# A change to a kernel

A Trainium2 kernel in Tile. Each change is traced through the code before it is run; then its result is given, and at the end why.

## The inputs

From the reference program:

~~~python
kernel_name = 'mk_adj_preln_d1_adj_256_c98efe'
def setup_inputs(seed: int = 0):
    np.random.seed(seed)
    _w = jnp.asarray
    def _rec_inputs():
        import jax
        import jax.numpy as jnp
        _gk = jax.random.key(seed)
        x = 7.22e-05 + 1 * jax.random.normal(jax.random.fold_in(_gk, 1), (32, 512, 256), jnp.float32)
        _w = (1.0 + jnp.arange(512, dtype=jnp.float32)) ** -0.5
        _w = _w / _w.mean()
        _pij = jnp.clip(0.0625 * _w[:, None] * _w[None, :], 0.0, 1.0)
        _a = jax.random.uniform(jax.random.fold_in(_gk, 2), (32, 512, 512)) < _pij
        _a = jnp.logical_or(_a, jnp.swapaxes(_a, -1, -2))
        _a = jnp.logical_or(_a, jnp.eye(512, dtype=bool))
        _af = _a.astype(jnp.float32)
        adj = _af
        return x, adj
    x, adj = _rec_inputs()
    def _L0_gnn_setup():
        import jax, jax.numpy as jnp
        import numpy as np
        from jax import lax
        DIM = 256
        EPS = 1e-05
        def _bn(h, g, b, m, v):
            scale = g / jnp.sqrt(v + EPS)
            return h * scale[None, :, None] + (b - m * scale)[None, :, None]
        def _conv1d(h, w, pad):
            return lax.conv_general_dilated(h, w, window_strides=(1,), padding=[(pad, pad)], dimension_numbers=('NCH', 'OIH', 'NCH'))
        key = jax.random.key(seed)
        ks = jax.random.split(key, 16)
        bs, n, d = (16, 2048, DIM)
        s = 0.05
        return {'x': jax.random.normal(ks[0], (bs, n, d), jnp.float32), 'mask': jnp.ones((bs, n, n), jnp.float32), 'w_se': jax.random.normal(ks[1], (3, d), jnp.float32) * s, 'b_se': jnp.zeros((3,), jnp.float32), 'conv1_w': jax.random.normal(ks[2], (d, d, 1), jnp.float32) * s, 'bn1_g': jnp.ones((d,), jnp.float32), 'bn1_b': jnp.zeros((d,), jnp.float32), 'bn1_m': jnp.zeros((d,), jnp.float32), 'bn1_v': jnp.ones((d,), jnp.float32), 'conv2_w': jax.random.normal(ks[3], (d, d, 17), jnp.float32) * s, 'bn2_g': jnp.ones((d,), jnp.float32), 'bn2_b': jnp.zeros((d,), jnp.float32), 'bn2_m': jnp.zeros((d,), jnp.float32), 'bn2_v': jnp.ones((d,), jnp.float32), 'w_msg': jax.random.normal(ks[4], (d, d), jnp.float32) * s, 'b_msg': jnp.zeros((d,), jnp.float32), 'w_ih': jax.random.normal(ks[5], (3 * d, 2 * d), jnp.float32) * s, 'b_ih': jnp.zeros((3 * d,), jnp.float32), 'w_hh': jax.random.normal(ks[6], (3 * d, d), jnp.float32) * s, 'b_hh': jnp.zeros((3 * d,), jnp.float32)}
    _L0_gnn_all = _L0_gnn_setup()
    _L0_gnn_in = {k: v for k, v in _L0_gnn_all.items() if k in ('w_se', 'b_se', 'conv1_w', 'bn1_g', 'bn1_b', 'bn1_m', 'bn1_v', 'conv2_w', 'bn2_g', 'bn2_b', 'bn2_m', 'bn2_v', 'w_msg', 'b_msg', 'w_ih', 'b_ih', 'w_hh', 'b_hh', )}
    del _L0_gnn_all
    return {
        "x": x,
        "adj": adj,
        "L0_gnn_w_se": _L0_gnn_in["w_se"],
        "L0_gnn_b_se": _L0_gnn_in["b_se"],
        "L0_gnn_conv1_w": _L0_gnn_in["conv1_w"],
        "L0_gnn_bn1_g": _L0_gnn_in["bn1_g"],
        "L0_gnn_bn1_b": _L0_gnn_in["bn1_b"],
        "L0_gnn_bn1_m": _L0_gnn_in["bn1_m"],
        "L0_gnn_bn1_v": _L0_gnn_in["bn1_v"],
        "L0_gnn_conv2_w": _L0_gnn_in["conv2_w"],
        "L0_gnn_bn2_g": _L0_gnn_in["bn2_g"],
        "L0_gnn_bn2_b": _L0_gnn_in["bn2_b"],
        "L0_gnn_bn2_m": _L0_gnn_in["bn2_m"],
        "L0_gnn_bn2_v": _L0_gnn_in["bn2_v"],
        "L0_gnn_w_msg": _L0_gnn_in["w_msg"],
        "L0_gnn_b_msg": _L0_gnn_in["b_msg"],
        "L0_gnn_w_ih": _L0_gnn_in["w_ih"],
        "L0_gnn_b_ih": _L0_gnn_in["b_ih"],
        "L0_gnn_w_hh": _L0_gnn_in["w_hh"],
        "L0_gnn_b_hh": _L0_gnn_in["b_hh"],
    }
~~~

## The kernel

This version passes the check below. Parts that the changes do not touch are left out, as marked.

~~~python
from contextlib import ExitStack
import concourse.bass as bass
import concourse.tile as tile
from concourse import mybir
from concourse.masks import make_identity
from concourse._compat import with_exitstack
F32 = mybir.dt.float32
AF = mybir.ActivationFunctionType
ALU = mybir.AluOpType
PSUM = bass.MemoryType.PSUM
P = 128
EPS = 1e-5
# ... lines 13 to 24 left out
from itertools import islice
G = 4
U = 29
Q = 18
STARTS = (0, 116, 252, 388, 523, 658, 793, 928)
NG = len(STARTS) - 1
UG = max(j - i for i, j in zip(STARTS, STARTS[1:]))
PER = (STARTS[-1] - STARTS[1]) / (NG - 1) / U
# ... lines 33 to 38 stand in the diff
def kernel_body(
    ctx: ExitStack,
    tc: tile.TileContext,
    x: bass.AP,
    adj: bass.AP,
# ... lines 44 to 50 left out
    w_ih: bass.AP,
    w_hh: bass.AP,
    out: bass.AP,
):
    nc = tc.nc
    B, N, D = x.shape
    NT = N // P
    ND = D // P
# ... lines 59 to 62 left out
    const = ctx.enter_context(tc.tile_pool(name="const", bufs=1))
    front = ctx.enter_context(tc.tile_pool(name="front", bufs=2))
    cv = ctx.enter_context(tc.tile_pool(name="cv", bufs=1))
    dram = ctx.enter_context(tc.tile_pool(name="dram", bufs=1, space=bass.MemoryType.DRAM))
    acc = ctx.enter_context(tc.tile_pool(name="acc", bufs=3, space=PSUM))
# ... lines 68 to 71 left out
    late = None
    now = 5.0
    LAG = 0.6
# ... lines 75 to 91 left out
    def matmul(ps, lhsT, rhs, **more):
        nonlocal now
        now += max(0.223, 0.005 + elements(ps) / 600.0)
        nc.tensor.matmul(ps, lhsT, rhs, **more)
# ... lines 96 to 100 left out
        for _ in range(n):
# ... lines 102 to 108 left out
    def later(t, f):
        LATER.append((t, f))
        LATER.sort(key=lambda e: e[0])
    def settle():
        while LATER:
            LATER.pop(0)[1]()
# ... lines 115 to 125 left out
    XS, HT, HB, HR, HR_AT, HG, XN, XR = {}, {}, {}, {}, {}, {}, {}, {}
# ... lines 127 to 133 left out
    def fetch(b, xs=None):
        XS[b] = front.tile([P, NT, D], F32, name="x_sb", bufs=2) if xs is None else xs
        step = NT // 2 if b == 0 else NT
# ... lines 137 to 148 left out
            HR[b] = front.tile([P, ND, N], F32, name="hT", bufs=2)
            nc.sync.dma_start(HR[b], HD[b])
            HR_AT[b] = now + 8.0
    def load_graph(b):
        if b < B and b not in HG and begun > b:
            settle_stores()
            HG[b] = front.tile([P, ND, N], F32, name="hTg", bufs=1)
            nc.sync.dma_start(HG[b], HD[b])
    def load_gates(b):
        if b >= B or b in HB:
            return
        settle_stores()
        HB[b] = late.tile([P, ND, N], F32, name="hTb", bufs=2)
        nc.sync.dma_start(HB[b], HD[b])
        HB_AT[b] = now + 8.0
    def load_conv(b):
        if b < B and b not in XC and evacuated.get(b, 1e9) <= now:
            XC[b] = late.tile([P, ND, N], F32, name="xconv", bufs=2)
            nc.sync.dma_start(XC[b], CD[b])
            XC_AT[b] = now + 7.0
    def residual(b):
        if b not in XC or b in RES or now < max(XC_AT.get(b, 1e9), HB_AT.get(b, 1e9)):
            return
        dve.tensor_tensor(XC[b], XC[b], HB[b], op=ALU.add)
        RES[b] = 1e9
        def relu():
            act.activation(XC[b], XC[b], AF.Relu)
            RES[b] = act.free + LAG
        later(dve.free + 0.3, relu)
    def load_sums(b, d):
        if b < B and (b, d) not in XN:
# ... lines 180 to 185 stand in the diff
    nc.sync.dma_start(vec, vecs)
    w1 = const.tile([P, ND, D], F32)
    nc.sync.dma_start(w1, conv1_w)
    prep_ctx = ExitStack()
    prep = prep_ctx.enter_context(tc.tile_pool(name="prep", bufs=1))
    wraw = prep.tile([P, ND, 2, 3, 3, D], F32)
    nc.gpsimd.memset(wraw[:, :, 0, 0, 0, :], 0.0)
    wflat = wraw.rearrange("p i a b c o -> p i (a b c) o")
    wmsg = const.tile([P, ND, D + 3], F32)
    bmsg = const.tile([P, D + 3], F32)
# ... lines 196 to 199 left out
    def rsqrt(dst, var):
        n = dst.shape[-1]
        t = front.tile([P, 4], F32, name="veps")
        dve.tensor_scalar(t[:, :n], var, EPS, None, op0=ALU.add)
        nc.gpsimd.tensor_tensor(dst, t[:, :n], mhalf[:, :n], op=ALU.pow)
    def bn_affine(name):
# ... lines 206 to 215 stand in the diff
    h1 = const.tile([P, Q * RV], F32)
    def input_of(g):
        return h1[:, : Q * sizes(g)[3]].rearrange("p (q i v) -> p q i v", q=Q, i=ND)
    def zeros(g):
        at = input_of(g)
        for b in range(B + 1):
            v = U * b - STARTS[g]
            if 0 <= v <= sizes(g)[0]:
                nc.gpsimd.memset(at[:, : Q if v == sizes(g)[0] else LEAD, :, v : v + 1], 0.0)
                if v > 0:
                    nc.gpsimd.memset(at[:, Q - 1 : Q, :, v - 1 : v], 0.0)
    zeros(0)
    class Graphs:
        def __init__(self):
            self.masks, self.asked = {}, 0
            self.aug = front.tile([P, NT, 5], F32, name="aug", bufs=1)
            self.augr = front.tile([P, NT, 4, 32], F32, name="augr", bufs=1)
            self.augl = front.tile([P, NT, 32], F32, name="augl", bufs=1)
# ... lines 234 to 236 left out
            self.left = front.tile([P, P], F32, name="left", bufs=1)
            self.right = front.tile([P, N], F32, name="right", bufs=1)
        def ask(self, more):
            for k in range(self.asked, min(self.asked + more, NT * B)):
                b, c = k // NT, k % NT
                m = self.masks[b, c] = front.tile([P, N], F32, name="m_sb", bufs=4)
# ... lines 243 to 245 left out
                for g in range(P // 32 if b >= TURNED else 0):
                    at = c * P + 32 * g
# ... lines 248 to 253 left out
    def norm(b):
# ... lines 255 to 259 left out
        step = NT // 2 if b == 0 else NT
# ... lines 261 to 291 left out
            HT[b] = front.tile([P, ND, N], F32, name="hT", bufs=2)
        ps = bank()
# ... lines 294 to 299 left out
    def conv1(g, b, o):
        hT = HT[b] if g == 0 else HR[b]
        v0, at = U * b - STARTS[g], input_of(g)
        first, last = max(0, -v0), min(U, sizes(g)[0] - v0)
        n0 = Q * first - LEAD if first else 0
        n1 = Q * last + LEAD if last < U else N
        ps = bank()
# ... lines 307 to 311 left out
        parts = [
# ... lines 313 to 326 left out
    def fives(src, n, rv, new, again=None):
        flat = src.rearrange("p q e -> p (q e)")
        def get(k, some=n):
            return src[:, k : k + 3 * some - 2 : 3, :]
        def sub(dst, a, b):
            some = n if a < 3 else n - 1
            dve.tensor_tensor(dst[:, :some, :], get(a, some), get(b, some), op=ALU.subtract)
            if a > 2:
                at = [src[:, 3 * n - 3 + b, :], flat[:, (b - 3) * rv + 1 : (b - 2) * rv + 1]]
                dve.tensor_tensor(
                    dst[:, some, :], flat[:, (a - 3) * rv + 1 : (a - 2) * rv + 1], at[b > 2],
                    op=ALU.subtract,
                )
        def less2(dst, a, b):
            dve.scalar_tensor_tensor(dst, a, -2.0, b, op0=ALU.mult, op1=ALU.add)
        d1 = new()
        sub(d1, 3, 1)
        yield d1
        t = new()
        sub(t, 2, 0)
        yield None
        less2(t, t, d1)
        yield t
        if not again:
            t = new()
        sub(t, 4, 2)
        yield None
        less2(t, d1, t)
        yield t
        f2 = new()
        sub(f2, 3, 2)
        yield None
        t = new()
        sub(t, 2, 1)
        yield None
        less2(t, t, f2)
        yield t
        less2(f2, get(1), f2)
        yield f2
    def phases(name, n, rv, bufs):
        t = cv.tile([P, n * RV], F32, name=name, bufs=bufs)
        return t[:, : n * rv].rearrange("p (q e) -> p q e", e=rv)
    def operands(g):
        rv = sizes(g)[3]
        h = h1[:, : Q * rv].rearrange("p (q e) -> p q e", q=Q)
# ... lines 372 to 378 stand in the diff
        d02 = bass.AP(d0.tensor, d0.offset, [d0.ap[0], (1, 2), (1, rv)])
        dve.tensor_tensor(
            xd, d02, x2[:, 1:2, :].to_broadcast([P, 2, rv]), op=ALU.subtract
        )
        return xd
    WD = [dram.tile([P, 3, ND, D], F32, name=f"wd{n}") for n in range(25)]
    def taps_of(get, new, inplace):
        t = new()
        dve.scalar_tensor_tensor(t, get(1), 2.0, get(0), op0=ALU.mult, op1=ALU.add)
        dve.scalar_tensor_tensor(t, get(2), 4.0, t, op0=ALU.mult, op1=ALU.add)
        yield t
        yield get(0)
        yield get(2)
        t = new()
        dve.tensor_tensor(t, get(0), get(1), op=ALU.subtract)
        dve.tensor_tensor(t, t, get(2), op=ALU.add)
        yield t
        s = t if inplace else new()
# ... lines 397 to 403 stand in the diff
        taken += 1
        return cv.tile([P, ND, D], F32, name="w", bufs=RING)
    def weights_first():
        outer = [
            taps_of(
                lambda k, i=i: wraw[:, i, :, :, k, :],
                lambda i=i: prep.tile([P, 2, 3, D], F32, name=f"g{i}", bufs=1),
# ... lines 411 to 414 left out
        for j1 in ORDER:
            g = []
            for o in outer:
                g.append(next(o))
                yield 0.0
            inner = [
                taps_of(
                    lambda k, i=i: g[i][:, :, k, :],
                    lambda i=i: prep.tile([P, 2, D], F32, name=f"gg{i}", bufs=2),
# ... lines 424 to 477 left out
    def summed(g):
        nonlocal read
        y = None
        _, nh, nz, _ = sizes(g)
        def columns(name, **more):
            return cv.tile([P, NZ], F32, name=name, **more)[:, :nz]
        def add(dst, a, b, op=ALU.add):
            SUMS.append((sums_at, lambda: dve.tensor_tensor(dst, a, b, op=op)))
# ... lines 486 to 504 left out
        for j1 in ORDER:
# ... lines 506 to 525 left out
            add(n2, n1, n2, ALU.subtract)
            more(n1, n1, 2.0, n2, ALU.subtract)
            add(zends, zends, n1[:, None, :].to_broadcast([P, 2, nz]))
            more(z[:, 1, :], n3, 2.0, n2)
            read = summed_to + len(SUMS)
            if j1 == 3:
                def first(z=z):
                    nonlocal y
                    y = cv.tile([P, 9 * NZ], F32, name="y")[:, : 9 * nz].rearrange("p (e f n) -> p e f n", e=3, f=3)
                    for f in range(3):
                        later(dve.free + 0.1, lambda f=f: act.activation(
                            y[:, :, f], z, AF.Copy, scale=float(1 << f)
                        ))
                SUMS.append((None, first))
            elif j1 in (0, 4):
                onto(j1 // 2, z)
            else:
                for f in range(3):
                    onto(f, z, ALU.subtract if (f, j1) == (1, 2) else ALU.add)
        SUMS.append((sums_at, lambda: EVAC.extend(
            (dve.free + 0.3, y, g, b, o) for b in batches(g) for o in range(ND)
        )))
        yield
    EVAC, PARTS = [], []
    def batches(g):
# ... lines 551 to 557 stand in the diff
        v0 = U * b - STARTS[g]
        first, last = max(0, -v0), min(U, nu - v0)
        c = o * nu + v0 + first
        ys = y.rearrange("p e f (h n) -> p (e f) h n", h=2)
        if g == 0 and b < 2:
            if o == 0:
                XC[b] = late.tile([P, ND, N], F32, name="xconv", bufs=2)
            full = N // Q
            for dst, src in (
                (XC[b][:, o, : Q * full].rearrange("p (u h k) -> p k h u", h=2, k=9), ys[:, :, :, c : c + full]),
                (XC[b][:, o, Q * full :], ys[:, : N - Q * full, 0, c + full]),
            ):
                act.activation(
                    dst, src, AF.Identity, bias=bn2_sh[:, o : o + 1], scale=bn2_sc[:, o : o + 1]
                )
# ... lines 573 to 579 stand in the diff
            AF.Identity, bias=bn2_sh[:, o : o + 1], scale=bn2_sc[:, o : o + 1],
        )
        act.free += 0.7
        PARTS.append(act.free + 5.0)
        n0, n1 = Q * first, min(Q * last, N)
        later(act.free + 0.4, lambda: nc.gpsimd.dma_start(CD[b][:, o, n0:n1], part[:, : n1 - n0]))
# ... lines 586 to 593 stand in the diff
    wide = in_product = exp_waits = False
    pair = None
    freed, made, made_at, bank_at = -1, 0, 0.0, 0.0
    def all_operands():
        for g in range(NG):
            yield from operands(g)
    xs = all_operands()
    def operand_some():
        nonlocal freed
        if len(X2) >= min(at_product + 1 + AHEAD, 25 * NG) or len(X2) >= 25 * made:
# ... lines 604 to 607 left out
        if got is not None:
            X2.append(got)
            X_AT.append(dve.free + LAG)
            if len(X2) % 25 == 21:
                freed = len(X2) // 25
        return True
# ... lines 614 to 620 stand in the diff
    def convolution():
        nonlocal at_product, cps, wide, in_product, pair
        def product(ps, *terms, clear=(True, True)):
            for o in range(ND):
                pairs = [
                    (w[k][:, i, o * P : (o + 1) * P], t[:, at + i * (nu + 1) : at + i * (nu + 1) + nu])
                    for k, t, at in terms
                    for i in range(ND)
                ]
                for n, (lhsT, rhs) in enumerate(pairs):
                    matmul(
                        ps[:, o * nu : (o + 1) * nu], lhsT, rhs,
                        start=(n == 0 and clear[o]), stop=(n == len(pairs) - 1),
                        skip_group_check=True,
                    )
        done = None
        def hand():
            nonlocal done, in_product
            in_product = False
            if done is not None:
                got, done = done, None
                sums.send(got)
        for g in range(NG):
            sums = summed(g)
            next(sums)
            nu, nh, nz, rv = sizes(g)
# ... lines 647 to 652 left out
            for n in range(25):
                at_product = m = 25 * g + n
# ... lines 655 to 675 left out
                w, x2 = WS[m], X2[m]
                if g == 0:
                    ps = cps.tile([P, N], F32, name="ps_c")[:, :nz]
                    d0, d1, d2 = (x2[:, 0, :], 0), (x2[:, 1, :], 0), (x2[:, 0, :], 1)
# ... lines 680 to 683 left out
                else:
                    in_product = True
                    ps = [bank_[:, :nh] for bank_ in pair]
                    if n == LONE:
                        for k in range(2):
                            product(ps[k], (1, x2[:, 1 - k, :], k), clear=(True, False))
                    else:
                        product(ps[0], (2, x2[:, 1, :], 0), clear=(True, False))
                        act.activation(ps[1], ps[0], AF.Copy)
                        yield act.free + LAG
                        load_weights(W_BASE[m] + 1)
                        for k in range(2):
                            product(ps[k], (k, XD[m][:, k, :], 0), clear=(False, False))
                        del XD[m]
                WS[m] = X2[m] = None
                done = ps if g > 0 else [ps]
                if g > 0:
                    later(now + 0.3, hand)
                at_product = m + 1
                yield now
                if g > 0:
# ... lines 705 to 718 stand in the diff
        dve.tensor_tensor(msg[:, c, :], ps[:, :D], bmsg[:, :D], op=ALU.add)
        dve.tensor_tensor(gr.aug[:, c, :3], ps[:, D:], bmsg[:, D:], op=ALU.add)
        if c % 2:
            m = msg[:, c - 1 : c + 1, :]
# ... lines 723 to 729 stand in the diff
        dve.tensor_scalar(augl[:, :, 3:4], aug[:, :, 4:5], -1.0, None, op0=ALU.mult)
        dve.tensor_copy(
            gr.augr[:, :, :, :5], aug[:, :, None, :].to_broadcast([P, NT, 4, 5])
        )
    def factors_t():
        settle_stores()
        ps = bank()
        turn(ps[:, :P], gr.augl.rearrange("p c k -> p (c k)"))
        act.activation(gr.left, ps[:, :P], AF.Copy)
        ps = bank()
        for c in range(NT):
            turn(ps[:, c * P : (c + 1) * P], gr.augr[:, c].rearrange("p r k -> p (r k)"))
        act.activation(gr.right, ps, AF.Copy)
    def kernel_exp(at):
        nonlocal now, bank_at, exp_waits
        exp_waits = False
        if not wide:
            extra = acc.tile([P, N], F32, name="ps_acc")
# ... lines 748 to 750 left out
        for c in range(NT):
            k = slice(32 * c, 32 * c + 5)
# ... lines 753 to 759 left out
    def masked(b, at, c):
        if (b, c) not in gr.masks:
            gr.ask(NT * b + c + 1 - gr.asked)
        if b < TURNED:
            m, ps = gr.masks.pop((b, c)), bank()
            for k in range(NT):
                turn(ps[:, k * P : (k + 1) * P], m[:, k * P : (k + 1) * P])
            part = at[:, :, c * P : (c + 1) * P]
            dve.tensor_tensor(part, ps.rearrange("p (k n) -> p k n", k=NT), part, op=ALU.mult)
            later(now + 1.0, lambda: gr.ask(1))
            return
        dve.transpose(gr.right, gr.masks.pop((b, c)))
        if c > 0:
            gr.ask(1)
        dve.tensor_tensor(at[:, c, :], gr.right, at[:, c, :], op=ALU.mult)
    def gather(b, msg, at, d):
        ps = bank()
        matmul_sum(ps, [(msg[:, c, d * P : (d + 1) * P], at[:, c, :]) for c in range(NT)])
        sums = gr.right if d == 0 else at[:, 0, :]
        act.activation(sums, ps, AF.Copy)
# ... lines 780 to 782 left out
    def blocks(t, rows, o):
        for g in range(P // 32):
            at = o * P + 32 * g
            nc.sync.dma_start(
                t[32 * g : 32 * g + 32, :].rearrange("i (k j) -> i k j", j=32),
                rows[:, :, at : at + 32],
# ... lines 789 to 795 stand in the diff
        if b >= TURNED:
            yield lambda: b not in NORMS
            yield NORM_AT[b]
            xs = XS.pop(b)
            nc.gpsimd.dma_start(XD_[b].rearrange("(c p) d -> p c d", p=P), xs)
# ... lines 801 to 806 left out
            HT[b] = front.tile([P, ND, N], F32, name="hT", bufs=2)
# ... lines 808 to 815 left out
            if b + 2 < B:
                later(now + 2.0, lambda: load(b + 2))
# ... lines 818 to 838 left out
    def graph(b):
        nonlocal told, exp_waits
# ... lines 841 to 844 left out
        elif b not in HG:
# ... lines 846 to 848 left out
        for c in range(NT):
# ... lines 850 to 853 left out
        yield dve.free + LAG
        load_graph(b + 1)
        factors_t()
        yield act.free + LAG
        settle_stores()
        at = front.tile([P, NT, N], F32, name="at", bufs=1)
# ... lines 860 to 863 left out
        kernel_exp(at)
        yield act.free + 0.3
        for n in range(NT):
            masked(b, at, n)
            if n < NT - 1:
                yield dve.free - 0.2
        settle()
        yield dve.free + LAG
        for d in range(ND):
            gather(b, msg, at, d)
            if d == 0 and b >= TURNED:
# ... lines 875 to 889 stand in the diff
        x_in = []
        def cols(o, g):
            return slice(g * D + o * P, g * D + (o + 1) * P)
        def products(ps, o, g, ks, then=None, of=None, clear=True):
            sources = ((whh, 0), (wih, 0), (wih, ND))
            of = of or ks
            for k in ks:
                w, at = sources[k]
                for i in range(ND):
                    matmul(
                        ps, w[:, at + i, cols(o, g)], hT[:, i, :] if k == 0 else x_in[2 * k - 2 + i],
                        start=(clear and k == of[0] and i == 0), stop=(k == of[-1] and i == ND - 1),
                        skip_group_check=True,
                    )
                if k == ks[-1] and then is not None:
                    then()
                if k == 2 and o == ND - 1 and g == 2:
                    for d in range(ND):
# ... lines 908 to 919 stand in the diff
                dve.transpose(r[:, s], z[:, s])
# ... lines 921 to 932 stand in the diff
            return b == B - 1 and o == ND - 1
# ... lines 934 to 940 stand in the diff
            dve.scalar_tensor_tensor(y, turned, 0.5, y, op0=ALU.mult, op1=ALU.add)
        def store(y, o, s):
            for g in range(P // 32):
                at = slice(32 * g, 32 * g + 32)
                dst = OB[b][:, s.start // 32 : s.stop // 32, o * P + 32 * g : o * P + 32 * g + 32]
                src = y[at, s].rearrange("i (k j) -> i k j", j=32)
                if is_last(o):
# ... lines 948 to 971 stand in the diff
                    )
                    hidden_at = dve.free + 0.3
            def reset_later(ps_h, s=slice(0, N)):
                halves.append((ps_h, s))
# ... lines 976 to 1017 stand in the diff
                reset_hidden()
                yield hidden_at
# ... lines 1020 to 1026 stand in the diff
                    matmul(
                        ps[:, s], wih[:, j, cols(o, 2)], x_in[j][:, s],
                        start=False, stop=(j == 2 * ND - 1), skip_group_check=True,
                    )
# ... lines 1031 to 1036 stand in the diff
            return False
        if EVAC if SUMS[0][0] is None else SUMS[0][0] > max(now, dve.free) + 0.1:
            return False
        sum_all(summed_to + 1)
        return True
# ... lines 1042 to 1046 left out
    def background():
        nonlocal turn_of
        if norm_ahead():
            return True
        near = at_product + 2
        first = [(len(WS), prepare_some), (len(X2), operand_some)]
        for n, some in sorted(first, key=lambda e: e[0]):
# ... lines 1054 to 1057 left out
        for m in range(max(25, at_product), min(len(WS), 50)):
# ... lines 1059 to 1061 left out
        for _ in range(3):
# ... lines 1063 to 1066 left out
    def fill():
        while LATER and LATER[0][0] <= now:
            LATER.pop(0)[1]()
        if EVAC:
            evacuate()
        for b in (gating, gating + 1):
            if b in HB:
# ... lines 1074 to 1079 stand in the diff
        for b in range(B):
            yield from graph(b)
    def all_begins():
        for b in range(G, B):
            yield lambda: b in XS and not rows_wait
            yield from begin(b)
    rows_wait = turning = False
    def all_rows():
        nonlocal rows_wait
        for b in range(G):
            yield from begin(b)
            yield act.free + LAG
            yield from rows(0, b)
        for g in range(1, NG):
            for b in batches(g):
                yield lambda: (
                    freed >= g - 1 and begun > b and not turning and at_product >= 25 * g - 4
# ... lines 1097 to 1101 left out
                if b + 1 in batches(g) and b + 1 < begun:
                    later(now + 2.5, lambda b=b: load_row(b + 1))
                yield HR_AT[b]
                yield from rows(g, b)
# ... lines 1106 to 1121 left out
    unused, waits = acc.tile([P, N], F32, name="ps_acc"), 0
    keep_warm(16)
    load(0)
    while 0 in NORMS:
# ... lines 1126 to 1143 left out
    for b in (2, 3):
        at = (b - 2) * NT * D
# ... lines 1146 to 1154 left out
    while streams:
        names = [k for k in streams if hold[k] is None or hold[k]()]
        able = [k for k in names if ready[k] <= now]
        if not able:
# ... lines 1159 to 1161 left out
            if waits % 4 == 3 and not HB:
# ... lines 1163 to 1186 left out
def kernel(**inputs):
# ... lines 1188 to 1192 left out
    given = {k: _np.asarray(v) for k, v in inputs.items()}
# ... lines 1194 to 1209 left out
    for name, a in sent.items():
        a = _np.ascontiguousarray(a)
        arrays[f"in_{name}_dram"] = a
        args.append(nc.dram_tensor(f"in_{name}_dram", a.shape, _mybir.dt.from_np(a.dtype), kind="ExternalInput").ap())
    shape, dtype = _OUT
    args.append(nc.dram_tensor("out_0_dram", shape, _mybir.dt.from_np(_np.dtype(dtype)), kind="ExternalOutput").ap())
# ... lines 1216 to 1219 left out
~~~

## The check

Each version is built for the chip and then run in the instruction-level simulator with its race detector on. The run must end, and the outputs must be finite and agree with the reference within bounds. A version can fail by a data race, a semaphore race, a deadlock, NaN or inf, wrong values, a read of memory that it has not written, or a refusal by the build. The simulator fills memory that was never written with NaN and refuses most reads of bytes that still belong to an earlier tile. Tile gives a tile its slot at its first write; tiles of one tag take their slots in the order in which the code first writes them, while other ready work may be reordered; a deadlock over slots is found when the kernel is built.

## Change 1, to the kernel above

~~~diff
--- before.py
+++ after.py
@@ -33,6 +33,7 @@
 TURNED = 8
 LEAD = 9
 LONE = 6
+HALF = 256
 ORDER = (3, 0, 4, 2, 1)
 GSCALE = (0.5, -0.5, -1.0 / 6.0, 1.0 / 6.0, 1.0)
 @with_exitstack
@@ -180,6 +181,7 @@
             settle_stores()
             XN[b, d] = late.tile([P, N], F32, name="xnb", bufs=2)
             nc.sync.dma_start(XN[b, d], ND_[b, d])
+            XN_AT[b] = now + 6.0
     fetch(0)
     fetch(1)
     vec = const.tile([P, _NCOL], F32)
@@ -206,10 +208,10 @@
         g, bb, m, v = (vec[:, _COL[f"{name}_{k}"] : _COL[f"{name}_{k}"] + ND] for k in "gbmv")
         sc = const.tile([P, ND], F32, name=f"{name}_scale")
         sh = const.tile([P, ND], F32, name=f"{name}_shift")
-        rs = front.tile([P, ND], F32, name="bn_rs")
+        rs = front.tile([P, ND], F32, name="bn_rs", bufs=1)
         rsqrt(rs, v)
         dve.tensor_tensor(sc, g, rs, op=ALU.mult)
-        t = front.tile([P, ND], F32, name="bn_t")
+        t = front.tile([P, ND], F32, name="bn_t", bufs=1)
         dve.tensor_tensor(t, m, sc, op=ALU.mult)
         dve.tensor_tensor(sh, bb, t, op=ALU.subtract)
         return sc, sh
@@ -372,7 +374,7 @@
         for x1 in fives(h, 6, rv, lambda: phases("x1", 6, rv, 2), again=True):
             yield None
             if x1 is not None:
-                yield from fives(x1, 2, rv, lambda: phases("x2", 2, rv, 7))
+                yield from fives(x1, 2, rv, lambda: phases("x2", 2, rv, 6))
     def ends(x2, rv):
         xd = phases("xd", 2, rv, 2)
         d0 = x2[:, 0, :]
@@ -397,7 +399,9 @@
         dve.scalar_tensor_tensor(s, get(1), 2.0, t, op0=ALU.mult, op1=ALU.add)
         yield s
     WS, W_AT = [], []
-    RING = 9
+    RING = 6
+    PLAIN = 7
+    FIRST_FAST = 1
     W_BASE, taken = [], 0
     def new_w():
         nonlocal taken
@@ -551,7 +555,7 @@
         return range(STARTS[g] // U, (STARTS[g + 1] - 1) // U + 1)
     def evacuate():
         t, y, g, b, o = EVAC[0]
-        if now < t or act.free > now + 0.9 or len(PARTS) > 2 and now < PARTS[-3]:
+        if now < t or act.free > now + 0.9 or len(PARTS) > 1 and now < PARTS[-2]:
             return False
         EVAC.pop(0)
         nu, nh, _, _ = sizes(g)
@@ -573,7 +577,7 @@
             if o == ND - 1:
                 evacuated[b] = XC_AT[b] = act.free + 0.7 + LAG
             return True
-        part = late.tile([P, Q * U], F32, name="part", bufs=3)[:, : Q * (last - first)]
+        part = late.tile([P, Q * U], F32, name="part", bufs=2)[:, : Q * (last - first)]
         act.activation(
             part.rearrange("p (u h k) -> p k h u", h=2, k=9),
             ys[:, :, :, c : c + last - first],
@@ -586,8 +590,8 @@
         if o == ND - 1 and last == U:
             evacuated[b] = PARTS[-1]
         return True
-    AHEAD = 4
-    HB_AT, gating = {}, 0
+    AHEAD, SOON = 3, -1
+    HB_AT, XN_AT, gating = {}, {}, 0
     XC, XC_AT, RES, evacuated = {}, {}, {}, {}
     X2, X_AT, XD = [], [], {}
     at_product = 0
@@ -614,7 +618,7 @@
     prepare, prepare_at = weights_first(), 26.0
     def prepare_some():
         nonlocal prepare_at
-        if len(WS) >= 25 or len(WS) >= at_product + 5 or now < prepare_at:
+        if len(WS) >= 25 or len(WS) >= at_product + 3 or now < prepare_at:
             return False
         prepare_at = next(prepare)
         return True
@@ -705,14 +709,53 @@
                     yield lambda: done is None
             hand()
     def late_pools():
-        nonlocal late, wih, whh
+        nonlocal late, wih, whh, wsum, tsum
         prep_ctx.close()
         late = ctx.enter_context(tc.tile_pool(name="late", bufs=1))
         whh = late.tile([P, ND, 3 * D], F32, name="whh")
         wih = late.tile([P, 2 * ND, 3 * D], F32, name="wih")
         nc.sync.dma_start(whh, w_hh)
         nc.sync.dma_start(wih, w_ih)
-    wih = whh = None
+        wsum = late.tile([P, 2, 3, D], F32, name="wsum")
+        tsum = [
+            [late.tile([P, n, HALF], F32, name=f"t{k}_{j}") for j, n in enumerate((2, 1, 1))]
+            for k in range(2)
+        ]
+    wih = whh = wsum = tsum = None
+    def weight_sums():
+        for k, w in enumerate((whh, wih)):
+            a11, a12 = w[:, 0, :D], w[:, 1, :D]
+            a21, a22 = w[:, 0, D : 2 * D], w[:, 1, D : 2 * D]
+            s1, s2, s4 = (wsum[:, k, j, :] for j in range(3))
+            dve.tensor_tensor(s1, a21, a22, op=ALU.add)
+            dve.tensor_tensor(s2, s1, a11, op=ALU.subtract)
+            dve.tensor_tensor(s4, a12, s2, op=ALU.subtract)
+            dve.tensor_tensor(a21, a11, a21, op=ALU.subtract)
+    OPEN, NEW, NEW_DONE, NEW_B, MIXED = 0, [], [], [FIRST_FAST], [0, 0]
+    UPDATED, LEFT = [0, 0], [0]
+    T_AT, T_STEP = {}, {}
+    sums_free = [FIRST_FAST, FIRST_FAST]
+    def data_sums(b):
+        step = T_STEP.get(b, 0)
+        if step == 6 or b >= B - PLAIN or sums_free[step > 3] != b:
+            return
+        n, k = divmod(step, 2)
+        if (RES if k else HB_AT).get(b, 1e9) > now:
+            return
+        t = XC[b] if k else HB[b]
+        t13, t2, t4 = tsum[k]
+        if n == 0:
+            dve.tensor_tensor(
+                t13, t[:, :, HALF:], t[:, 0, :].rearrange("p (h n) -> p h n", h=2),
+                op=ALU.subtract,
+            )
+        elif n == 1:
+            dve.tensor_tensor(t2[:, 0], t[:, 1, HALF:], t13[:, 0], op=ALU.subtract)
+        else:
+            dve.tensor_tensor(t4[:, 0], t[:, 1, :HALF], t2[:, 0], op=ALU.subtract)
+        T_STEP[b] = step + 1
+        if k == 1:
+            T_AT[b, n] = dve.free + 0.3
     def messages(b, msg, c):
         ps = bank()[:, : D + 3]
         matmul_sum(ps, [(HG[b][:, i, c * P : (c + 1) * P], wmsg[:, i, :]) for i in range(ND)])
@@ -723,7 +766,7 @@
             later(dve.free + 0.3, lambda: act.activation(m, m, AF.Relu))
     def factors():
         aug, augl = gr.aug, gr.augl
-        sq = front.tile([P, NT, 3], F32, name="sq")
+        sq = front.tile([P, NT, 3], F32, name="sq", bufs=1)
         dve.tensor_tensor(sq, aug[:, :, :3], aug[:, :, :3], op=ALU.mult)
         dve.tensor_reduce(aug[:, :, 4:5], sq, axis=mybir.AxisListType.X, op=ALU.add)
         dve.tensor_scalar(augl[:, :, :3], aug[:, :, :3], 2.0, None, op0=ALU.mult)
@@ -789,7 +832,7 @@
             )
     def load_res(b, o):
         if (b, o) not in XR:
-            XR[b, o] = late.tile([P, Q * U], F32, name="part", bufs=3)[:, :N]
+            XR[b, o] = late.tile([P, Q * U], F32, name="part", bufs=2)[:, :N]
             blocks(XR[b, o], XB[b], o)
     def begin(b):
         nonlocal begun, turning
@@ -875,15 +918,16 @@
                 gr.ask(1)
             yield now
     def gates(b):
-        nonlocal gating
+        nonlocal gating, OPEN
         load_gates(b)
         gating = b
         if b < B - 1:
             nc.sync.dma_start(out[b], x[b])
         else:
             nc.sync.dma_start(out[b][:, :P], x[b][:, :P])
-        load_sums(b, 0)
-        load_sums(b, 1)
+        if not NEW:
+            load_sums(b, 0)
+            load_sums(b, 1)
         if b == 0:
             yield now + 8.0
         hT = HB[b]
@@ -908,12 +952,14 @@
                         later(now + 2.0, lambda d=d: load_sums(b + 1, d))
                 yield now
         def mix_next(r, ps_n, z, o, s):
+            MIXED[0] += 1
             act.activation(
                 r[:, s], ps_n[:, s], AF.Tanh,
                 bias=vec[:, _COL["b_ih"] + 2 * ND + o : _COL["b_ih"] + 2 * ND + o + 1],
             )
             later(act.free + 0.3, lambda: mix_last(r, z, o, s))
         def mix_last(r, z, o, s):
+            LEFT[0] += 1
             if is_last(o):
                 y = XR[b, o]
                 dve.tensor_tensor(z[:, s], z[:, s], r[:, s], op=ALU.mult)
@@ -921,12 +967,14 @@
                 dve.tensor_tensor(y[:, s], r[:, s], y[:, s], op=ALU.add)
                 later(dve.free + 0.4, lambda: store(y, o, s))
                 return
-            t = late.tile([P, N], F32, name="o_sb", bufs=2)
+            t = late.tile([P, N], F32, name="o_sb", bufs=1)
             dve.tensor_tensor(t, hT[:, o, :], r, op=ALU.subtract)
             dve.scalar_tensor_tensor(t, z, 1.0, t, op0=ALU.add, op1=ALU.mult)
             dve.scalar_tensor_tensor(r, t, 0.5, r, op0=ALU.mult, op1=ALU.add)
             later(dve.free, lambda: leave(r, t, o))
         def leave(r, t, o):
+            nonlocal OPEN
+            OPEN -= 1
             dve.transpose(t, r)
             later(dve.free + 0.4, lambda: store(t, o, slice(0, N)))
         def is_last(o):
@@ -934,7 +982,8 @@
         def mix_ahead(z, o):
             load_res(b, o)
             y = XR[b, o]
-            zh, turned = (late.tile([P, Q * U], F32, name="part", bufs=3)[:, :N] for _ in range(2))
+            zh = late.tile([P, Q * U], F32, name="part", bufs=2)[:, :N]
+            turned = late.tile([P, N], F32, name="o_sb", bufs=1)
             dve.scalar_tensor_tensor(zh, z, 1.0, hT[:, o, :], op0=ALU.add, op1=ALU.mult)
             dve.tensor_scalar(z, z, -0.5, 0.5, op0=ALU.mult, op1=ALU.add)
             dve.transpose(turned, zh)
@@ -948,24 +997,53 @@
                     (nc.scalar if g % 2 else nc.sync).dma_start(dst, src)
                 else:
                     nc.gpsimd.dma_start(dst, src, accum_op=ALU.add)
-        for o in range(ND):
+        fast = FIRST_FAST <= b < B - PLAIN
+        if b == B - PLAIN:
+            for w, at in ((whh, w_hh), (wih, w_ih)):
+                nc.sync.dma_start(w[:, 0, D : 2 * D], at[:, 0, D : 2 * D])
+        def some_new(n):
+            if not NEW:
+                return
+            yield now
+            hidden, at, then, last = NEW_DONE[0]
+            hidden()
+            if at() == 0.0:
+                settle()
+                hidden()
+            yield at()
+            while NEW and n > 0:
+                NEW.pop(0)()
+                n -= 1
+                if last and len(NEW) == 2:
+                    for d in range(ND):
+                        later(now + 0.5, lambda d=d: load_sums(NEW_B[0] + 1, d))
+                if not NEW:
+                    NEW_DONE.pop()
+                    then()
+                    if last:
+                        NEW_B[0] += 1
+                yield now
+        def unit(o):
             r = z = None
             def reset():
                 nonlocal r
-                settle()
                 if is_last(o):
                     load_res(b, o)
+                if OPEN > 1:
+                    settle()
                 r = late.tile([P, N], F32, name="r", bufs=2)
                 act.activation(r, ps_r, AF.Tanh, bias=brz[:, o : o + 1], scale=0.5)
+                r_made.append(1)
+                later(act.free + 0.3, reset_hidden)
             def hidden_half(ps_h, s=slice(0, N)):
                 act.activation(
                     ps_h[:, s], ps_h[:, s], AF.Identity, bias=bn[:, o : o + 1], scale=0.5
                 )
-            halves = []
+            halves, r_made = [], []
             hidden_at = 0.0
             def reset_hidden():
                 nonlocal hidden_at
-                while halves:
+                while halves and r_made:
                     ps, s = halves.pop(0)
                     dve.scalar_tensor_tensor(
                         ps[:, s], r[:, s], 1.0, ps[:, s], op0=ALU.add, op1=ALU.mult
@@ -976,42 +1054,174 @@
                 later(act.free + 0.3, reset_hidden)
             def update():
                 nonlocal z
+                UPDATED[0] += 1
+                if LEFT[0] < MIXED[0]:
+                    settle()
                 z = late.tile([P, N], F32, name="z")
                 act.activation(
                     z, ps_z, AF.Tanh, bias=brz[:, ND + o : ND + o + 1], scale=0.5
                 )
             def mix(ps_n, s=slice(0, N)):
+                nonlocal OPEN
+                OPEN += 1
+                MIXED[1] += not fast
                 later(now + 0.3, lambda r=r, z=z, o=o: mix_next(r, ps_n, z, o, s))
-            ps_r = acc.tile([P, N], F32, name="ps_acc")
-            ps_h = None
-            yield from products(ps_r, o, 0, (0,), of=(0, 2))
-            if o == 0:
-                ps_h = acc.tile([P, N], F32, name="ps_acc")
-                yield from products(ps_h, o, 2, (0,), lambda: hidden_half(ps_h))
-                yield lambda: RES.get(b, 1e9) < 1e9
-                yield RES[b]
-                x_in.extend([XC[b][:, i, :] for i in range(ND)] + [XN[b, d] for d in range(ND)])
-            yield from products(ps_r, o, 0, (1, 2), reset, (0, 2))
-            if ps_h is None and not is_last(o):
-                ps_h = acc.tile([P, N], F32, name="ps_acc")
-                yield from products(ps_h, o, 2, (0,), lambda: hidden_half(ps_h))
-            if ps_h is not None:
+            if fast:
+                if o == 0:
+                    if b == FIRST_FAST:
+                        weight_sums()
+                    if RES.get(b, 1e9) > now:
+                        yield from some_new(4)
+                        yield lambda: RES.get(b, 1e9) < 1e9
+                        yield RES[b]
+                lo, hi = slice(0, HALF), slice(HALF, N)
+                sources = ((whh, hT), (wih, XC[b]))
+                def term(ps, weight, data, begin=False, end=False):
+                    for k, (w, t) in enumerate(sources):
+                        matmul(
+                            ps, weight(k, w), data(k, t),
+                            start=(begin and k == 0), stop=(end and k == 1), skip_group_check=True,
+                        )
+                def given(i, g):
+                    return lambda k, w: w[:, i, cols(o, g)]
+                def summed_w(j):
+                    return lambda k, w: wsum[:, k, j, o * P : (o + 1) * P]
+                def part_of(i, s):
+                    return lambda k, t: t[:, i, s]
+                def summed_t(j):
+                    at, n = ((0, 0), (0, 1), (1, 0), (2, 0))[j]
+                    return lambda k, t: tsum[k][at][:, n]
+                def hidden(ps, i):
+                    matmul(
+                        ps, whh[:, i, cols(o, 2)], hT[:, i, :],
+                        start=(i == 0), stop=(i == ND - 1), skip_group_check=True,
+                    )
+                    if i == ND - 1:
+                        hidden_half(ps)
+                    yield now
+                def spread(ps, k):
+                    if dve.free < now + SOON:
+                        yield max(now, fifth_at)
+                        dve.tensor_tensor(ps[:, hi], ps_z[:, lo], fifth, op=ALU.add)
+                        return dve.free + 0.3
+                    yield now
+                    act.activation(ps[:, hi], ps_z[:, lo], AF.Copy)
+                    owed.add(k)
+                    return act.free + LAG
+                def settle_owed(ps, k, then):
+                    if k not in owed:
+                        then()
+                        return
+                    dve.tensor_tensor(ps[:, hi], ps[:, hi], fifth, op=ALU.add)
+                    later(dve.free + 0.2, then)
+                ps_r = acc.tile([P, N], F32, name="ps_acc")
+                term(ps_r[:, lo], given(0, 0), part_of(0, lo), begin=True)
+                if UPDATED[0] < UPDATED[1]:
+                    yield now + 0.5
+                    if UPDATED[0] < UPDATED[1]:
+                        settle()
+                ps_z = acc.tile([P, N], F32, name="ps_acc")
+                act.activation(ps_z[:, lo], ps_r[:, lo], AF.Copy)
+                copy_at = act.free + LAG
+                yield now
+                yield from some_new(4 if o == 0 else 2)
+                if o == 0:
+                    for d in range(ND):
+                        load_sums(b, d)
+                    x_in.extend([XC[b][:, i, :] for i in range(ND)] + [XN[b, d] for d in range(ND)])
+                    yield lambda: (b, 1) in T_AT
+                    yield T_AT[b, 1]
+                yield copy_at
+                term(ps_r[:, hi], summed_w(0), summed_t(0))
+                term(ps_r[:, lo], given(1, 0), part_of(1, lo))
+                term(ps_z[:, lo], summed_w(1), summed_t(2))
+                fifth = late.tile([P, HALF], F32, name="fifth")
+                act.activation(fifth, ps_r[:, hi], AF.Copy)
+                fifth_at = act.free + 0.3
+                owed = set()
+                r_at = yield from spread(ps_r, 0)
+                ps_h = None
+                if o == 0 and MIXED[0] == MIXED[1]:
+                    ps_h = acc.tile([P, N], F32, name="ps_acc")
+                    yield from hidden(ps_h, 0)
+                    yield from hidden(ps_h, 1)
+                yield from some_new(4)
+                yield r_at
+                term(ps_z[:, lo], given(0, 1), summed_t(1))
+                if o == ND - 1:
+                    sums_free[0] = b + 1
+                z_at = yield from spread(ps_z, 1)
+                term(ps_r[:, hi], summed_w(2), part_of(1, hi))
+                yield XN_AT[b]
+                yield from products(ps_r, o, 0, (2,), lambda: settle_owed(ps_r, 0, reset), clear=False)
+                if ps_h is None:
+                    if MIXED[0] < MIXED[1]:
+                        yield now + 0.5
+                        if MIXED[0] < MIXED[1]:
+                            settle()
+                    ps_h = acc.tile([P, N], F32, name="ps_acc")
+                    yield from hidden(ps_h, 0)
+                    yield from hidden(ps_h, 1)
                 reset_later(ps_h)
-            else:
-                parts = []
-                for s in (slice(0, N - P), slice(N - P, N)):
-                    ps = acc.tile([P, N], F32, name="ps_acc")
-                    parts.append((ps, s))
-                    for i in range(ND):
-                        matmul(
-                            ps[:, s], whh[:, i, cols(o, 2)], hT[:, i, s],
-                            start=(i == 0), stop=(i == ND - 1), skip_group_check=True,
-                        )
-                    hidden_half(ps, s)
-                    reset_later(ps, s)
-                    yield now
-            ps_z = acc.tile([P, N], F32, name="ps_acc")
-            yield from products(ps_z, o, 1, (0, 1, 2), update)
+                if o == 0:
+                    yield lambda: (b, 2) in T_AT
+                    yield T_AT[b, 2]
+                yield z_at
+                term(ps_z[:, lo], given(1, 1), summed_t(3))
+                if o == ND - 1:
+                    sums_free[1] = b + 1
+                yield now
+                UPDATED[1] += 1
+                yield from products(ps_z, o, 1, (2,), lambda: settle_owed(ps_z, 1, update), clear=False)
+                if o == 0:
+                    load_gates(b + 1)
+                def new(k, i, end, ps_h=ps_h, o=o):
+                    matmul(
+                        ps_h, wih[:, k * ND + i, cols(o, 2)], x_in[2 * k + i],
+                        start=False, stop=end, skip_group_check=True,
+                    )
+                order = (0, 1) if o == 0 else (1, 0)
+                NEW.extend(
+                    (lambda k=k, i=i, n=n: new(k, i, n == 3))
+                    for n, (k, i) in enumerate((k, i) for k in order for i in range(ND))
+                )
+                NEW_DONE.append((reset_hidden, lambda: hidden_at, lambda ps_h=ps_h: mix(ps_h), o == ND - 1))
+                MIXED[1] += 1
+                return
+            elif NEW:
+                yield from some_new(4)
+            if not fast:
+                ps_r = acc.tile([P, N], F32, name="ps_acc")
+                ps_h = None
+                yield from products(ps_r, o, 0, (0,), of=(0, 2))
+                if o == 0:
+                    ps_h = acc.tile([P, N], F32, name="ps_acc")
+                    yield from products(ps_h, o, 2, (0,), lambda: hidden_half(ps_h))
+                    yield lambda: RES.get(b, 1e9) < 1e9
+                    yield RES[b]
+                    x_in.extend([XC[b][:, i, :] for i in range(ND)] + [XN[b, d] for d in range(ND)])
+                yield from products(ps_r, o, 0, (1, 2), reset, (0, 2))
+                if ps_h is None and not is_last(o):
+                    ps_h = acc.tile([P, N], F32, name="ps_acc")
+                    yield from products(ps_h, o, 2, (0,), lambda: hidden_half(ps_h))
+                if ps_h is not None:
+                    reset_later(ps_h)
+                else:
+                    parts = []
+                    for s in (slice(0, N - P), slice(N - P, N)):
+                        ps = acc.tile([P, N], F32, name="ps_acc")
+                        parts.append((ps, s))
+                        for i in range(ND):
+                            matmul(
+                                ps[:, s], whh[:, i, cols(o, 2)], hT[:, i, s],
+                                start=(i == 0), stop=(i == ND - 1), skip_group_check=True,
+                            )
+                        hidden_half(ps, s)
+                        reset_later(ps, s)
+                        yield now
+                ps_z = acc.tile([P, N], F32, name="ps_acc")
+                UPDATED[1] += 1
+                yield from products(ps_z, o, 1, (0, 1, 2), update)
             if o == 0:
                 load_gates(b + 1)
             if not is_last(o):
@@ -1020,7 +1230,7 @@
                 yield from products(
                     ps_h, o, 2, (1, 2) if o == 0 else (2, 1), lambda: mix(ps_h), clear=False
                 )
-                continue
+                return
             later(act.free + 0.2, lambda: mix_ahead(z, o))
             for ps, s in parts:
                 for j in range(2 * ND):
@@ -1031,6 +1241,8 @@
                 mix(ps, s)
                 yield now
             settle()
+        for o in range(ND):
+            yield from unit(o)
     turn_of = 0
     def sum_some():
         if not SUMS:
@@ -1074,6 +1286,7 @@
                 load_conv(b)
                 if dve.free < now + 1.5:
                     residual(b)
+                    data_sums(b)
         while dve.free < now + 1.5 and background():
             pass
     def all_graphs():
~~~

### Trace

1. The diff in order.
- `HALF = 256`; `XN_AT[b]` set in `load_sums`.
- `bn_rs`, `bn_t`, `sq` drop to one buffer; tag `x2` 7 to 6; `RING` 9 to 6, with `PLAIN = 7`, `FIRST_FAST = 1`.
- `part` 3 to 2 and the test in `evacuate`; `AHEAD` 4 to 3; `prepare_some` from +5 to +3.
- `late_pools` adds `wsum` and six `tsum` tiles; `weight_sums` overwrites part of `whh` and `wih`; `data_sums` fills `tsum`.
- `o_sb` 2 to 1; `mix_ahead` takes `turned` from `o_sb`.
- `gates` is split into `unit(o)`. For b = 1..B-8 it forms r and z by seven half products and defers the last n products in `NEW`.
- `fill` calls `data_sums`.

2. Is the algebra right? The blocks are b11 = t[0,lo], b12 = t[0,hi], b21 = t[1,lo], b22 = t[1,hi]. `t13` gives b12-b11 (t1) and, from the second half of `t[:, 0, :]`, b22-b12 (t3). `t2` is b22-t1, and `t4` is b21-t2. Weights: s1 = a21+a22, s2 = s1-a11, s4 = a12-s2, and a21 becomes s3 = a11-a21.
   - `ps_r[lo]`: p1 = a11·b11, then `given(1, 0)` adds a12·b21, which is c11.
   - `ps_z[lo]`: copied p1, plus s2·t2, is u2. `ps_r[hi]` holds s1·t1 = p5, saved in `fifth`, then becomes u2+p5, plus s4·b22: c12.
   - `ps_z[lo]` adds s3·t3 to u3; `ps_z[hi]` = u3+p5, which is c22; `ps_z[lo]` adds a22·(b21-t2): c21.
   All four match, and `summed_t` maps 0,1,2,3 to t1,t3,t2,t4 in agreement.

3. The `owed` branch of `spread` copies only u2 (or u3) and `settle_owed` adds `fifth` after the last matmul. Addition commutes, and `then` follows that add. `fifth` has one slot, but both adds are emitted inside the same unit, before the next `fifth`.

4. Written bits of `ps_r`. The first `term` starts on `lo`; the Trainium skill's PSUM page says such a matmul clears bits over the whole 2 KiB bank. So p5 on `hi` with `start=False` overwrites and sets bits. A later VectorE write leaves them set, so s4·b22 adds.

5. Written bits of `ps_z`: no matmul of this tile ever starts. The seed p1 in `lo`, and the engine-written `hi`, survive only if the bank's earlier user left all 512 columns set. The same page states that such a matmul overwrites where the bit is clear. Who used the bank? Batch 0 is plain: units 0 and 1 each write `ps_r`, `ps_h`, `ps_z` over all N columns with a start, through acc's three slots. Fast `ps_r` ends with both halves set, `ps_h` with 512 set, and `ps_z` clears nothing. The 384/128 split tiles occur only for `is_last`, after every fast unit. `kernel_exp` takes `extra` from acc while not `wide`. Where `bank()` takes its tile is left out; a narrow user such as `messages` (259 columns) in this tag would matter. Apart from those and `unused`, which is made before batch 0's units, the printed acc users by name leave the bits set.

6. Operand rules. `dve.tensor_tensor(ps[:, hi], ps_z[:, lo], fifth)` has one PSUM input and one in SBUF; a second PSUM input would read as zeros by the skill's PSUM page. The ScalarE copies PSUM to PSUM are fp32. `settle_owed` also has one PSUM input. All legal.

7. Overwritten a21. Batch 0's z products are emitted before batch 1's `weight_sums`, so Tile orders them. At b == B-7 the two DMAs restore columns D:2D of row 0; the pending `NEW` reads only gate 2 columns, and plain z products follow the reload. `wih` rows ND and up are untouched.

8. `data_sums`: `sums_free` starts [1,1]. Batch 1 runs steps 0 to 5; steps 0-3 wait for `sums_free[0]`, set after the last unit's t3 term; steps 4-5 for `sums_free[1]`, set after t4. Odd steps wait for `RES`, so relu is emitted. `T_AT[b, 1]` and `[b, 2]` are awaited before their terms; step 3 covers t1, t3 and t2. `fill` covers gating, so the waits end.

9. `NEW` across batches. For the last unit the order is XN first, then XC; `load_sums(NEW_B + 1)` is queued when two remain, after both XN reads. `load_conv(b+2)` needs HB[b+2], loaded only at the end of unit 0 of b+1, after `some_new(4)` emptied the list. So XC[b]'s readers precede the reuse. At b = B-7 the `elif NEW` path drains first, and the load, queued 0.5 later, comes before `x_in.extend` because four products' time passes.

10. Could `z` still be None when `mix` captures it? `update` may wait in LATER at `dve.free + 0.2`. The normal path settles through `UPDATED` before `ps_z`. The early drains spend at least 4 × 0.86 of model time after `hidden_at`, so the callback is due first unless VectorE is far behind. Suspicion mostly closed.

11. acc order per fast unit is r, z, h. A new `ps_z` waits for `update` (guarded by `UPDATED`), a new `ps_h` for `mix_next` (guarded by `MIXED`). `MIXED[1]` rises once per unit: at `NEW_DONE.append` when fast, in `mix` otherwise. A new `ps_r` has no guard of its own; in a fast unit the old one's `reset` is queued before `update`, and the `UPDATED` check comes before the copy out of the new `ps_r`, so likely no cycle forms. `OPEN` settles before a third `r`.

12. Smaller rings. `part`: the last unit holds XR and `zh`, two slots; `turned` follows unit 0's `leave`, queued much earlier. `evacuate` allows two outstanding. `x2` and `AHEAD` both drop by one. The loader against `RING` is left out.

13. Space: added 6 KiB `wsum`, 8 KiB `tsum`, 1 KiB `fifth`; removed 6 KiB of `w`, about 2 KiB each from `part`, `o_sb`, `x2`. Net growth is near 3 KiB, and the total cannot be formed.

14. Weighing. No printed line yields a certain fault. The riskiest access is the unstarted accumulation onto `ps_z`; batch 0's full-width starts over the three acc slots close it, subject to the unseen `bank()`. Space and slot timing are lesser doubts. The forecast is a pass.

Verdict before the run: it passes the check (chance of passing: 72 in 100).

### Result

The version passed the check. It also gave the right result on a Trainium2 chip.

## Why change 1 passed

A near version deadlocked:

~~~text
DeadlockException: Deadlock detected!
Tile part_14014 (needed by I-14017, InstStreamTranspose from kernel.py::90) is waiting for a slot of tag 'part' (without tag= or offset=, a tile's tag is its name) of pool 'late' (bufs=2); all of that tag's slots are held by part_13978, part_14013.
If the tiles on a line above must be live at the same time, raise bufs= for their tag or give some of them another tag.
  line 1426, in kernel: with _tile.TileContext(nc) as tc:
~~~

From that version to this one (the hunks that bear on the fault; 8 others are left out):

~~~diff
--- before.py
+++ after.py
@@ -982,5 +983,6 @@
             load_res(b, o)
             y = XR[b, o]
-            zh, turned = (late.tile([P, Q * U], F32, name="part", bufs=2)[:, :N] for _ in range(2))
+            zh = late.tile([P, Q * U], F32, name="part", bufs=2)[:, :N]
+            turned = late.tile([P, N], F32, name="o_sb", bufs=1)
             dve.scalar_tensor_tensor(zh, z, 1.0, hT[:, o, :], op0=ALU.add, op1=ALU.mult)
             dve.tensor_scalar(z, z, -0.5, 0.5, op0=ALU.mult, op1=ALU.add)
~~~

The tag `part` is cut from three slots to two, and the place where that could most easily break is the end of the last unit. There `load_res` makes `XR[b, o]` from `part`, and it lives until the final `store`. `mix_ahead` then makes `zh` from `part`, and `zh` is still needed as the source of `dve.transpose(turned, zh)`. That is two live tiles.

The near version took `turned` from `part` as well. Its message fits: part_14014, needed by an InstStreamTranspose, waits while part_13978 and part_14013 hold both slots; these are likely `turned`, `XR` and `zh`. The transpose that writes `turned` also reads `zh`, so `zh` cannot be released first, and `XR` is read later.

The line that keeps it right is `turned = late.tile([P, N], F32, name="o_sb", bufs=1)`. The earlier `o_sb` tile is the `t` of `mix_last`, whose last use is its store, so its slot can be released. In the kernel before the change, `bufs=3` gave all three a slot. The rule is from the message: tiles of one tag that must live together need as many slots. The other differing lines were not run separately.

The trace in hindsight. Step 12 decided it: "XR and `zh`, two slots; `turned` follows unit 0's `leave`". That is the real risk, stated briefly.

Step 9 has a phrase that is easily misread but true: "For the last unit the order is XN first, then XC". `order` is `(1, 0)` for o = 1, and `new` reads `x_in[2 * k + i]`, so k = 1 gives `x_in[2]` and `x_in[3]`, XN.

Step 11 has a false phrase: "`MIXED[1]` rises once per unit". In the last unit of the last batch `mix(ps, s)` runs once for each of the two parts, so `MIXED[1]` rises twice there, as `MIXED[0]` does. It does no harm, because only fast units test `MIXED[1]` and none follows.

Step 5 rested on the left-out `bank()`, step 12 on the left-out loader, and step 13 formed no total. The pass settles the space doubt and the ring deadlock for the build; the chip's right result supports the unstarted accumulation in `ps_z`.

To carry over. When a change cuts a tag's slots, count the tiles of that tag that one instruction and its later readers keep live together, at the rare last-iteration path too, and check that a tile moved to another tag finds its earlier holder's last use already issued.
